# A change to a kernel

A Trainium2 kernel in raw Bass. Each change is traced through the code before it is run; then its result is given, and at the end why.

## The inputs

From the reference program:

~~~python
kernel_name = 'mk_hybrid_d2_jaxref_r8_c39de5'
~~~

The reference program's inputs, by name, type and shape:

~~~text
L0_attn_a_x: float32 [1, 2048, 128]
L0_attn_a_qkv_w: float32 [384, 128]
L0_attn_a_qkv_b: float32 [384]
L0_attn_a_out_w: float32 [128, 128]
L0_attn_a_out_b: float32 [128]
L0_attn_b_wq: float32 [128, 128]
L0_attn_b_bq: float32 [128]
L0_attn_b_wk: float32 [32, 128]
L0_attn_b_bk: float32 [32]
L0_attn_b_wv: float32 [32, 128]
L0_attn_b_bv: float32 [32]
L0_attn_b_wo: float32 [128, 128]
L0_attn_b_bo: float32 [128]
L0_ffn_Wq: float32 [128, 512]
L0_ffn_Wk: float32 [128, 512]
L0_ffn_Wv: float32 [128, 512]
L0_ffn_Wqa: float32 [128, 64]
L0_ffn_Wqb: float32 [64, 512]
L0_ffn_Wka: float32 [128, 64]
L0_ffn_Wkb: float32 [64, 512]
L0_ffn_Wg1a: float32 [128, 16]
L0_ffn_Wg1b: float32 [16, 512]
L0_ffn_bg1: float32 [512]
L0_ffn_Wg2a: float32 [128, 16]
L0_ffn_Wg2b: float32 [16, 512]
L0_ffn_bg2: float32 [512]
L0_ffn_We: float32 [128, 4]
L0_ffn_Wga: float32 [128, 64]
L0_ffn_Wgb: float32 [64, 512]
L0_ffn_norm_w: float32 [64]
L0_ffn_Wo: float32 [512, 128]
L1_attn_a_in_proj_w: float32 [128, 512]
L1_attn_a_conv_w: float32 [256, 1, 4]
L1_attn_a_conv_b: float32 [256]
L1_attn_a_x_proj_w: float32 [256, 40]
L1_attn_a_dt_proj_w: float32 [8, 256]
L1_attn_a_dt_proj_b: float32 [256]
L1_attn_a_A_log: float32 [256, 16]
L1_attn_a_Dparam: float32 [256]
L1_attn_a_out_proj_w: float32 [256, 128]
L1_attn_b_p20_decay_log: float32 [64]
L1_attn_b_p20_theta: float32 [64]
L1_attn_b_ctrl_W: float32 [128, 544]
L1_attn_b_ctrl_b: float32 [544]
L1_attn_b_p20c_W: float32 [128, 384]
L1_attn_b_qconv_w: float32 [128, 4]
L1_attn_b_kconv_w: float32 [128, 4]
L1_attn_b_vconv_w: float32 [128, 4]
L1_attn_b_mnorm_scale: float32 [8]
L1_attn_b_vnorm_scale: float32 [128]
L1_attn_b_ramp_logit: float32 [128]
L1_attn_b_out_W: float32 [256, 128]
L1_attn_b_out_b: float32 [128]
L1_ffn_gate_w: float32 [8, 128]
L1_ffn_gate_bias: float32 [8]
L1_ffn_w1: float32 [8, 128, 128]
L1_ffn_w3: float32 [8, 128, 128]
L1_ffn_w2: float32 [8, 128, 128]
L1_ffn_sw1: float32 [256, 128]
L1_ffn_sw3: float32 [256, 128]
L1_ffn_sw2: float32 [128, 256]
~~~

## The kernel

This version passes the check below. Parts that the changes do not touch are left out, as marked.

~~~python
import math
from contextlib import ExitStack
import concourse.bass as bass
from concourse import mybir
F32 = mybir.dt.float32
BF16 = mybir.dt.bfloat16
ALU = mybir.AluOpType
ACT = mybir.ActivationFunctionType
AX = mybir.AxisListType
N = 2048
D = 128
NT = N // 128
# ... lines 13 to 18 left out
    def inc(self):
        self.made += 1
        return self.sem, self.step
class Queue:
    def __init__(self, engine):
        self.engine, self.past = engine, {}
    def wait_ge(self, signal, n):
        if n > 0 and self.past.get(signal, 0) < n:
            self.past[signal] = n
            if n > signal.given:
                self.engine.wait_ge(signal.sem, (n - signal.given) * signal.step)
# ... lines 30 to 38 left out
    def signals(self, names, step=1):
        return [Signal(self, n + self.uid(), step) for n in names.split()]
# ... lines 41 to 55 left out
        for signals in groups:
# ... lines 57 to 65 left out
def blk(b):
    return slice(b * 512, (b + 1) * 512)
def tile(t):
    return slice(t * 128, (t + 1) * 128)
class LayerNorm:
    def __init__(self, g, mem, banks, x_in=(), pool_from=NB, first=0, ready=None, unread=None, space=None):
        sb = lambda n, s: mem.enter_context(g.nc.sbuf_tensor(f"{n}{g.uid()}", s, F32))
        self.g, self.banks, self.x_in, self.pool_from = g, banks, x_in, pool_from
# ... lines 74 to 81 left out
        self.signals = [Signal(g, n + g.uid(), 1, k) for n, k in given.items()]
# ... lines 83 to 106 left out
        queue, engine, scaled = (g.pool, g.nc.gpsimd, self.scaled_on_pool) if on_pool else (g.dve, g.nc.vector, self.scaled)
# ... lines 108 to 154 left out
    def __init__(self, banks, uses, readers, after=None):
        self.banks, self.uses, self.readers, self.after = banks, uses, readers, after
        self.at = {use: i for i, use in enumerate(uses)}
    def bank(self, u, t):
        return self.banks[self.at[u, t] % len(self.banks)]
# ... lines 160 to 185 left out
def attention(g, w, weights_in, x_in=(), beside=None):
    nc, pe, dve, act, pool, sp = g.nc, g.pe, g.dve, g.act, g.pool, g.sp
    with ExitStack() as mem:
        norm = LayerNorm(g, mem, g.ps[4:8], x_in)
        sb = lambda n, s, d=F32: mem.enter_context(nc.sbuf_tensor(f"{n}{g.uid()}", s, d))
# ... lines 191 to 218 left out
        sums_added, sums_spread, outs_spread, halves_added, sums_inverted, normalised, o_projected, x_added = late
        units = [(0, 0)] + [(1, b) for b in range(NB)] + [(0, b) for b in range(1, NB)]
        half_of = lambda x, k: slice(64 * x, 64 * x + k)
# ... lines 222 to 235 left out
        def bank(*use):
            return Eb[at[use] % 3]
        def bank_read(*use):
            i = at[use] - 3
            if i < 0:
                return (bias_made, 1) if i == -3 else (v_copied, NB)
            what, n, x = uses[i]
            return (exped, 2 * n + x + 1) if what == "exp" else (max_copied, n + 1)
# ... lines 244 to 250 left out
        def on_pe():
# ... lines 252 to 269 left out
            def subtract(n, a):
                pe.wait_ge(choice_made, 4)
                pe.wait_ge((high, mid)[a], n + 1)
                nc.tensor.matmul(unit_bank(n)[:, :], minus[:, :], part[:, n, a, :], start=False, stop=True, skip_group_check=True).then_inc(*subtracted.inc())
# ... lines 274 to 290 left out
            def scores(m, x):
# ... lines 292 to 302 left out
                nc.tensor.matmul(Mb[m % 2][:, blk(x)], Q[p % 2][half_of(x, ROWS), tile(t)], K[p % 2][half_of(x, ROWS), blk(b)], start=True, stop=True).then_inc(*scored.inc())
            def scores_T(n, x):
# ... lines 305 to 307 left out
                pe.wait_ge(*bank_read("exp", n, x))
                nc.tensor.matmul(bank("exp", n, x)[:, :], K[p % 2][half_of(x, ROWS + PARTS), tile(t)], Q[p % 2][half_of(x, ROWS + PARTS), blk(j)],
                                 start=True, stop=True).then_inc(*scored_T.inc())
            def turn_max(s):
                pe.wait_ge(max_split, 4 * (s + 1))
                pe.wait_ge(*bank_read("turn", s, 0))
                nc.tensor.matmul(bank("turn", s, 0)[0:8 * PARTS, 0:128], nparts[:, :, :, :].rearrange("p x r t -> p (x r t)"), g.ident_bf[:, :],
                                 start=True, stop=True).then_inc(*max_turned.inc())
            def values(n, c):
                s, t = n // STAGE, n % STAGE
                cols = slice(256 * c, 256 * c + 256)
                pe.wait_ge(v_copied, NB)
                pe.wait_ge(evacuated, s)
                pe.wait_ge(exped, 2 * (n + 2))
                for x in range(2):
                    for k in range(2):
                        group = 32 * (2 * x + k)
                        i = nc.tensor.matmul(PVb[group:group + VD, cols], V[:, t + k, 2 * (s // NB) + x, :], PT[:, (n + k) % RING, x, cols],
                                             start=(t == 0 and c == 0), stop=(t == STAGE - 2), skip_group_check=True)
                i.then_inc(*valued.inc())
# ... lines 328 to 342 left out
            def make_outs(c):
                s, cols = STAGES - 1, slice(256 * c, 256 * c + 256)
                pe.wait_ge(x_added, 2 * (LAST - 1) + c + 1)
# ... lines 346 to 348 left out
            def project(j, c):
# ... lines 350 to 353 left out
                pe.wait_ge(x_added, 2 * (j - 1) + c + 1)
# ... lines 355 to 412 left out
        def on_dve():
# ... lines 414 to 460 left out
            def add_x(j, c):
# ... lines 462 to 464 left out
                nc.vector.tensor_tensor(x, x, g.ps[2 + c][:, 256:512].rearrange("p (t f) -> p t f", t=2), ALU.add).then_inc(*x_added.inc())
# ... lines 466 to 481 left out
        def on_act():
# ... lines 483 to 501 left out
            def fill_keys(i):
                nc.scalar.copy(K[i][:, :], g.ones_col[:, :].broadcast_to([128, N])).then_inc(*cleared.inc())
# ... lines 504 to 625 left out
        def on_sp():
# ... lines 627 to 637 left out
            def load_keys(loaded, p):
                for x in range(2):
                    h, r = 2 * p + x, 64 * x
                    for rows, parts in ((slice(r, r + 24), 3), (slice(r + 24, r + 40), 2), (slice(r + 40, r + 48), 1)):
                        nc.sync.dma_start(K[p % 2][rows, :], ks[0:parts, bass.ts(h, HD), :]).then_inc(*loaded.inc())
# ... lines 643 to 651 left out
            for s in range(STAGES):
                p = s // NB + 1
                send_negmax(s)
                if s == 0:
# ... lines 656 to 660 left out
                    load_queries(load_q[1], 1, slice(0, N))
# ... lines 662 to 664 left out
                if NB < s < STAGES - NB and s % NB in (1, 2):
# ... lines 666 to 668 left out
                    else:
                        load_queries(load_q[p % 2], p, slice(0, N))
# ... lines 671 to 675 left out
        on_dve()
        on_act()
        g.rest(x_added)
        g.close(early, dmas, main, late, norm.signals, beside.signals if beside else ())
FH, DK = 8, 64
NEXP = 4
# ... lines 682 to 688 stand in the diff
ENTRY_USES = (("turned", 0), ("glow", 0), ("low", 0), ("g0", 0), ("g1", 0), ("mask", 0), ("v", 0), ("klow", 0), ("q2", 0), ("same", 0), ("turned", 1),
              ("cum0", 0), ("cum1", 0), ("glow", 1), ("low", 1), ("k1", 0), ("q1", 0), ("g0", 1), ("g1", 1), ("rows", 0), ("gp", 0), ("logit", 1),
              ("tk1", 0), ("tq1", 0), ("tk0", 0), ("tq0", 0))
def gla_ffn(g, w, weights_in, normed=0):
    nc, pe, dve, act, pool = g.nc, g.pe, g.dve, g.act, g.pool
    with ExitStack() as mem:
# ... lines 695 to 702 stand in the diff
        half, half_dense = sb("half_mask", [128, NT, NEXP, 8]), sb("half_dense", [128, 4, 8])
        eh_rows = sb("exp_half_rows", [64, KD])
        falling = sb("falling", [128, 1, NEXP])
        tri_s = sb("same_expert_tri", [128, NT, 128], BF16)
        cum_s = sb("same_expert_cum", [128, NT, 128])
        two = lambda n, s: [sb(f"{n}{i}", s) for i in range(2)]
        gate, sg = two("out_gateT", [128, 4, 128]), sb("gate_sigmoid", [128, 512])
        v_t, vm = two("v_tile", [128, FH, DK]), two("v_experts", [128, FH, NEXP, DK])
        qg, kg = sb("q_decayed", [128, 2, KD]), two("k_decayed", [128, 2, KD])
        qT, kT = two("q_decayedT", [128, 2, 4, 128]), two("k_decayedT", [128, 2, 4, 128])
        eh = two("exp_second_half", [128, 4, ST])
# ... lines 714 to 716 left out
        sA, sB = sb("scores_dense", [128, 2, 4, 128]), sb("scores_expert", [128, 2, 4, 128])
        SS, U = sb("state_middle", [128, 4, ST, DK]), sb("state_end", [128, 4, ST, DK])
        dec = sb("state_decay", [128, 4, ST])
        qm = sb("q_experts", [128, NEXP, 4, 128])
        o_t, o_q = sb("outT_tile", [128, 4, 128]), sb("out_square", [128, 4, 128])
        hv = lambda ap: ap.rearrange("p (h e) -> p h e", h=FH)
        flat = lambda ap: ap[:, :, :].rearrange("p y t -> p (y t)")
        bc = lambda ap: ap.unsqueeze(2).broadcast_to([128, FH, DK])
        half_of = lambda x: slice(64 * x, 64 * x + 64)
        up = lambda ap: ap.unsqueeze(2).broadcast_to([128, ap.shape[1], NEXP])
        Abank, Obank, Dbank = g.ps[3:5], g.ps[5:7], g.ps[7]
# ... lines 728 to 734 stand in the diff
        gate_projected, gate_exped, gate_logged, gate_sigmoid, gate_made = s_gate
        s_gates = g.signals("gate_logits abs_made gate_exp gate_log gates_made cums_made exp_cums halves_made halves_exped halves_turned second_kept")
        gate_logits, abs_made, gate_exp, gate_log, gates_made, cums_made, exp_cums, halves_made, halves_exped, halves_turned, second_kept = s_gates
        s_keys = g.signals("v_made v_copied v_masked k_low k_steps k_exped k_made k_decayed q_low q_kept q_expert q_made q_dense")
        v_made, v_copied, v_masked, k_low, k_steps, k_exped, k_made, k_decayed, q_low, q_kept, q_expert, q_made, q_dense = s_keys
        s_turn = g.signals("k1_turned k1T k0_turned k0T q1_turned q1T q0_turned q0T")
        k1_turned, k1T, k0_turned, k0T, q1_turned, q1T, q0_turned, q0T = s_turn
        s_out = g.signals("decay_made decayed scored scores_masked scores_added experts_spread q_masked out_made out_copied kv_made kv_dense state_added")
        decay_made, decayed, scored, scores_masked, scores_added, experts_spread, q_masked, out_made, out_copied, kv_made, kv_dense, state_added = s_out
        s_end = g.signals("squared gated sums_made sums_log rms_made normalised projected x_added")
        squared, gated, sums_made, sums_log, rms_made, normalised, projected, x_added = s_end
        readers = dict(g0=(gates_made, 2, 1), g1=(gates_made, 2, 2), v=(v_copied, 1, 1), klow=(k_steps, 7, 2), rs=(sums_log, 1, 1), gp=(gate_made, 1, 1),
                       cum0=(exp_cums, 2, 1), cum1=(exp_cums, 2, 2), rows=(halves_exped, 1, 1), out=(x_added, 1, 1), k1=(k_decayed, 1, 1),
                       q2=(q_kept, 1, 1), tk1=(k1T, 1, 1), q1=(q_dense, 1, 1), tk0=(k0T, 1, 1), tq1=(q1T, 1, 1), tq0=(q0T, 1, 1),
                       turned=(norm.copied, 1, 1), low=(low_copied, 1, 1), glow=(gates_copied, 1, 1), mask=(mask_copied, 1, 1), same=(same_masked, 1, 1),
                       logit=(routed, 2, ROUTED_FIRST))
        uses = []
        for t in range(NT):
            tile_uses = [(u, t + USES_AHEAD.get(u, 1)) for u in TILE_USES if t + USES_AHEAD.get(u, 1) < NT]
            if t in LATE_MASKS:
                tile_uses = tile_uses[:-1] + [("mask", LATE_MASKS[t]), tile_uses[-1], ("same", LATE_MASKS[t])]
# ... lines 756 to 761 left out
        bank, bank_read = lambda u, t: part(u, t).bank(u, t), lambda u, t: part(u, t).before(u, t)
        norm.banks = [bank("turned", b) for b in range(NB)]
        gate_bank = lambda t: entry.bank("gp", 0) if t == 0 else Dbank
        first_logits = lambda b: logits[:, 0:EARLY, :] if b == 0 else bank("logit", b)[:, 0:4 * NEXP].rearrange("p (t e) -> p t e", e=NEXP)
        unused = next(k for k in range(3) if ring.banks[k] is not bank("rs", NT - 1) and ring.banks[k] is not bank("out", NT - 1))
        def on_pool():
# ... lines 768 to 774 left out
            nc.gpsimd.memset(half[:, :, :, :], 0.0).then_inc(*masks_begun.inc())
            nc.gpsimd.memset(half_dense[:, :, :], 0.0).then_inc(*masks_begun.inc())
            pool.wait_ge(masks_begun, 2)
            nc.gpsimd.tensor_copy(half_dense[:, 3, 0:2], g.half_col[:, :]).then_inc(*masks_begun.inc())
            for e in range(NEXP):
                i = nc.gpsimd.memset(falling[:, :, e:e + 1], float(NEXP - e))
            i.then_inc(*masks_begun.inc())
            pool.wait_ge(norm.scaled, 4)
            nc.gpsimd.memset(selR[:, :, :], 0.0).then_inc(*constants.inc())
            nc.gpsimd.memset(head_ones[:, :, :], 1.0).then_inc(*constants.inc())
            nc.gpsimd.memset(eh[1][:, :, :], 1.0).then_inc(*zeroed.inc())
            pool.wait_ge(constants, 5)
            nc.gpsimd.affine_select(out=selR[:, :, :], in_=selR[:, :, :], compare_op=ALU.not_equal, fill=1.0, base=0,
                                    pattern=[[-1, NEXP], [0, 128]], channel_multiplier=1).then_inc(*constants.inc())
            nc.gpsimd.affine_select(out=head_ones[:, 0, :], in_=head_ones[:, 0, :], compare_op=ALU.is_ge, fill=0.0, base=63,
# ... lines 790 to 799 stand in the diff
                pool.wait_ge(routed, ROUTED_FIRST if t < EARLY else ROUTED)
                pool.wait_ge(kv_dense, t - 1)
                for e in range(NEXP):
                    i = nc.gpsimd.tensor_scalar(vm[q][:, :, e, :], v_t[q][:, :, :], mask[:, t, e:e + 1], 1.0, ALU.mult, ALU.mult)
                i.then_inc(*v_masked.inc())
            def decay_state(t):
                pool.wait_ge(decay_made, t + 1)
                pool.wait_ge(state_added, 3 * t)
                pool.wait_ge(out_made, t)
                nc.gpsimd.tensor_tensor(SS[:, :, :, :].rearrange("p r s e -> p (r s) e"), U[:, :, :, :].rearrange("p r s e -> p (r s) e"),
                                        dec[:, :, :].rearrange("p r s -> p (r s)").unsqueeze(2).broadcast_to([128, 4 * ST, DK]), ALU.mult).then_inc(*decayed.inc())
            def add_scores(t):
                pool.wait_ge(scores_masked, 4 * t + 4)
                nc.gpsimd.tensor_tensor(sA[:, :, :, :], sA[:, :, :, :], sB[:, :, :, :], ALU.add).then_inc(*scores_added.inc())
            def apply_gate(t):
                pool.wait_ge(squared, t + 1)
                pool.wait_ge(gate_made, t + 1)
# ... lines 817 to 819 left out
            pool.wait_ge(zeroed, 2)
# ... lines 821 to 828 left out
        def on_pe():
            def low_gates(b):
                pe.wait_ge(norm.copied, b + 1)
                pe.wait_ge(*bank_read("glow", b))
                nc.tensor.matmul(bank("glow", b)[0:113, :], w["Wa"][:, 128:241], g.xnT[:, blk(b)], start=True, stop=True).then_inc(*gates_low.inc())
            def low_rank(b):
                pe.wait_ge(*bank_read("low", b))
                nc.tensor.matmul(bank("low", b)[:, :], w["Wa"][:, 0:128], g.xnT[:, blk(b)], start=True, stop=True).then_inc(*low_made.inc())
            def route(b):
                if b > 0:
                    pe.wait_ge(*bank_read("logit", b))
# ... lines 840 to 842 left out
            def turn(b):
                pe.wait_ge(*bank_read("turned", b))
                norm.turn(b)
            def turn_mask(r, b):
                pe.wait_ge(routed, ROUTED_FIRST if b == 0 else ROUTED)
                pe.wait_ge(*r.before("mask", b))
                for c in range(4):
                    i = nc.tensor.transpose(r.bank("mask", b)[0:NEXP, tile(c)], mask[:, 4 * b + c, :], g.ident[:, :])
# ... lines 851 to 857 left out
            def gate_project(t):
                if t == 0:
                    pe.wait_ge(*entry.before("gp", 0))
                else:
                    pe.wait_ge(q_masked, t)
# ... lines 863 to 866 left out
            def gate_logit(t, k):
                u, r = f"g{k}", 64 + 32 * k
                pe.wait_ge(gates_copied, t // 4 + 1)
                pe.wait_ge(*bank_read(u, t))
                nc.tensor.matmul(bank(u, t)[:, :], a2T[r:r + 17, tile(t)], w["Wc"][r:r + 17, :], start=True, stop=True).then_inc(*gate_logits.inc())
            def values(t):
                pe.wait_ge(*bank_read("v", t))
                nc.tensor.matmul(bank("v", t)[:, :], g.xnT[:, tile(t)], w["Wp"][:, 1024:1536], start=True, stop=True).then_inc(*v_made.inc())
            def low_keys(t):
                pe.wait_ge(*bank_read("klow", t))
                pe.wait_ge(low_copied, t // 4 + 1)
                nc.tensor.matmul(bank("klow", t)[:, :], a1T[64:128, tile(t)], w["Wb"][64:128, :], start=True, stop=True).then_inc(*k_low.inc())
            def cumulate(t):
                pe.wait_ge(gates_made, 2 * t + 2)
                pe.wait_ge(same_masked, t // 4 + 1)
                for k, lhs in ((0, g.cum[:, :]), (1, cum_s[:, t, :])):
                    u = f"cum{k}"
                    pe.wait_ge(*bank_read(u, t))
                    nc.tensor.matmul(bank(u, t)[:, :], lhs, gk[t % 2][:, k, :], start=True, stop=True).then_inc(*cums_made.inc())
            def halves(t):
                pe.wait_ge(*bank_read("rows", t))
                pe.wait_ge(masks_begun, 3)
                nc.tensor.matmul(bank("rows", t)[0:32, :], half_dense[:, :, :].rearrange("p s x -> p (s x)"), gk[t % 2][:, 0, :], start=True, stop=True)
                nc.tensor.matmul(bank("rows", t)[32:64, :], half[:, t, :, :].rearrange("p s x -> p (s x)"), gk[t % 2][:, 1, :], start=True, stop=True).then_inc(*halves_made.inc())
            def turn_halves(t):
                pe.wait_ge(halves_exped, t + 1)
                pe.wait_ge(second_kept, t)
                pe.wait_ge(q_masked, t)
                pe.wait_ge(gate_made, t + 1 if t else 0)
                for r in range(4):
                    i = nc.tensor.transpose(Dbank[:, 256 + 64 * r:320 + 64 * r], eh_rows[:, tile(r)], g.ident[0:64, 0:64])
                i.then_inc(*halves_turned.inc())
            def keys(t):
                pe.wait_ge(*bank_read("k1", t))
                nc.tensor.matmul(bank("k1", t)[:, :], g.xnT[:, tile(t)], w["Wp"][:, 512:1024], start=True, stop=True).then_inc(*k_made.inc())
            def low_queries(t):
                pe.wait_ge(*bank_read("q2", t))
                nc.tensor.matmul(bank("q2", t)[:, :], a1T[0:64, tile(t)], w["Wb"][0:64, :], start=True, stop=True).then_inc(*q_low.inc())
            def queries(t):
                pe.wait_ge(*bank_read("q1", t))
                nc.tensor.matmul(bank("q1", t)[:, :], g.xnT[:, tile(t)], w["Wp"][:, 0:512], start=True, stop=True).then_inc(*q_made.inc())
            def turn_heads(u, t, src, k):
                pe.wait_ge(*bank_read(u, t))
# ... lines 910 to 912 left out
            def turn_k1(t):
                pe.wait_ge(k_steps, 7 * t + 7)
                turn_heads("tk1", t, kg[t % 2], 1).then_inc(*k1_turned.inc())
            def turn_k0(t):
                pe.wait_ge(k_decayed, t + 1)
                turn_heads("tk0", t, kg[t % 2], 0).then_inc(*k0_turned.inc())
            def turn_q1(t):
                pe.wait_ge(q_expert, t + 1)
                turn_heads("tq1", t, qg, 1).then_inc(*q1_turned.inc())
            def turn_q0(t):
                pe.wait_ge(q_dense, t + 1)
                turn_heads("tq0", t, qg, 0).then_inc(*q0_turned.inc())
            def scores(t, k):
# ... lines 926 to 928 left out
                for y in range(4):
                    for x in range(2):
                        if t == 0 and y == 0 and k == 0:
                            pe.wait_ge(*entry.last(3 + x))
                        if k == 0:
                            pe.wait_ge(state_added, 3 * (t - 1) + x + 1)
                        else:
                            pe.wait_ge(scores_masked, 4 * t + x + 1)
                        i = nc.tensor.matmul(Abank[x][:, tile(y)], kT[q][half_of(x), k, y, :], qT[q][half_of(x), k, y, :], start=True, stop=True)
# ... lines 938 to 968 stand in the diff
                for yy in range(2):
# ... lines 970 to 976 stand in the diff
                for h in range(4 * x, 4 * x + 4):
                    i = nc.tensor.matmul(Abank[x][half_of(h % 2), (h // 2 % 2) * 256:(h // 2 % 2) * 256 + 256], kg[t % 2][:, 1, h * DK:(h + 1) * DK], vm[t % 2][:, h, :, :],
# ... lines 979 to 988 stand in the diff
                pe.wait_ge(*bank_read("rs", t))
                nc.tensor.matmul(bank("rs", t)[:, :], head_ones[:, :, :].rearrange("p x e -> p (x e)"), flat(o_q), start=True, stop=True).then_inc(*sums_made.inc())
            def project(t):
                pe.wait_ge(normalised, t + 1)
                pe.wait_ge(*bank_read("out", t))
# ... lines 994 to 997 left out
            g.keep_busy(Dbank, 9)
# ... lines 999 to 1005 left out
            values(0)
# ... lines 1007 to 1010 left out
            g.keep_busy(Dbank, 7)
# ... lines 1012 to 1021 left out
            g.keep_busy(Dbank, 6)
            turn_halves(0)
            turn_k1(0)
            turn_q1(0)
            turn_k0(0)
            turn_q0(0)
            for t in range(NT):
                after = t + 1 < NT
                scores(t, 0)
# ... lines 1031 to 1056 stand in the diff
                    g.keep_busy(ring.banks[unused], 5)
                sum_squares(t)
                if not after:
                    g.keep_busy(ring.banks[unused], 8)
# ... lines 1061 to 1069 stand in the diff
                    turn_mask(ring, LATE_MASKS[t])
                project(t)
                if t in LATE_MASKS:
                    same_expert(ring, LATE_MASKS[t])
                if t == LATE_BLOCKS:
                    turn(2)
# ... lines 1076 to 1080 left out
        def on_dve():
# ... lines 1082 to 1087 left out
            def choose_experts(k, r):
# ... lines 1089 to 1099 left out
                nc.vector.tensor_scalar(rws[:, r], rw[:, r], DK ** -0.5, None, ALU.mult).then_inc(*routed.inc())
                nc.vector.tensor_tensor(mask[:, r, :], prob[:, r, :], up(rw[:, r]), ALU.is_equal).then_inc(*routed.inc())
                dve.wait_ge(routed, done + 8)
                dve.wait_ge(masks_begun, 4)
                nc.vector.tensor_tensor(mask[:, r, :], mask[:, r, :], falling[:, :, :].broadcast_to([128, r.stop - r.start, NEXP]), ALU.mult).then_inc(*routed.inc())
# ... lines 1105 to 1109 left out
                dve.wait_ge(masks_begun, 1)
# ... lines 1111 to 1118 left out
            def weigh_gate(t):
                dve.wait_ge(gate_sigmoid, t + 1)
                dve.wait_ge(gated, t - 1)
                nc.vector.scalar_tensor_tensor(flat(gate[t % 2]), gate_bank(t)[:, :], w["norm"], sg[:, :], ALU.mult, ALU.mult).then_inc(*gate_made.inc())
# ... lines 1123 to 1127 left out
            def subtract_max(t):
# ... lines 1129 to 1134 left out
                nc.vector.tensor_tensor(hv(kg[t % 2][:, 1, :]), hv(ps[:, :]), bc(ks1[:, :]), ALU.subtract).then_inc(*k_steps.inc())
            def normalise_keys(t):
                k, at_ = kg[t % 2], 7 * t
# ... lines 1138 to 1147 left out
                dve.wait_ge(exp_cums, 2 * t + 2)
                nc.vector.tensor_tensor(k[:, 1, :], k[:, 1, :], en[:, 1, :], ALU.mult).then_inc(*k_steps.inc())
            def decay_keys(t):
                dve.wait_ge(k_made, t + 1)
                dve.wait_ge(exp_cums, 2 * t + 1)
                dve.wait_ge(kv_dense, t - 1)
                nc.vector.tensor_tensor(kg[t % 2][:, 0, :], bank("k1", t)[:, :], en[:, 0, :], ALU.mult).then_inc(*k_decayed.inc())
            def expert_queries(t):
                dve.wait_ge(q_kept, t + 1)
                dve.wait_ge(exp_cums, 2 * t + 2)
                nc.vector.tensor_tensor(qg[:, 1, :], qg[:, 1, :], eg[:, 1, :], ALU.mult).then_inc(*q_expert.inc())
            def dense_queries(t):
                dve.wait_ge(q_made, t + 1)
                dve.wait_ge(q0_turned, t)
                nc.vector.scalar_tensor_tensor(qg[:, 0, :], bank("q1", t)[:, :], DK ** -0.5, eg[:, 0, :], ALU.mult, ALU.mult).then_inc(*q_dense.inc())
# ... lines 1163 to 1169 left out
            def mask_scores(t, k):
                dst, mt = ((sA, g.tri[:, :]), (sB, tri_s[:, t, :]))[k]
                for x in range(2):
                    dve.wait_ge(scored, 4 * t + 2 * k + x + 1)
                    dve.wait_ge(out_made, t)
                    nc.vector.tensor_tensor(dst[:, x, :, :], Abank[x][:, :].rearrange("p (h t) -> p h t", h=4),
                                            mt.unsqueeze(1).broadcast_to([128, 4, 128]), ALU.mult).then_inc(*scores_masked.inc())
            def mask_queries(t):
                dve.wait_ge(experts_spread, t + 1)
                dve.wait_ge(q1T, t + 1)
                dve.wait_ge(out_made, t)
                nc.vector.tensor_tensor(qm[:, :, :, :], qT[t % 2][:, 1, :, :].unsqueeze(1).broadcast_to([128, NEXP, 4, 128]),
                                        Dbank[:, :].rearrange("p (e t) -> p e t", e=NEXP).unsqueeze(2).broadcast_to([128, NEXP, 4, 128]), ALU.mult).then_inc(*q_masked.inc())
            def add_state(t, x):
                dve.wait_ge(kv_made, 2 * t + x + 1)
                dve.wait_ge(decayed, t + 1)
                nc.vector.tensor_tensor(U[:, 2 * x:2 * x + 2, 1:ST, :], SS[:, 2 * x:2 * x + 2, 1:ST, :],
# ... lines 1187 to 1193 stand in the diff
                nc.vector.tensor_tensor(flat(o_t), flat(o_t), flat(o_q), ALU.mult).then_inc(*normalised.inc())
            def add_x(t):
                dve.wait_ge(projected, t + 1)
                nc.vector.tensor_tensor(g.x_tok[:, t, :], g.x_tok[:, t, :], bank("out", t)[:, 0:128], ALU.add).then_inc(*x_added.inc())
            first, others = slice(0, EARLY), slice(EARLY, NT)
            norm.statistics(0)
# ... lines 1200 to 1218 left out
            dve.wait_ge(zeroed, 2)
            state_decay(0)
            for t in range(NT):
                after = t + 1 < NT
# ... lines 1223 to 1225 left out
                if after:
                    subtract_max(t + 1)
                    normalise_keys(t + 1)
                    expert_queries(t + 1)
                if t + 2 < NT:
                    finish_gates(t + 2)
# ... lines 1232 to 1243 stand in the diff
                    choose_experts(1, others)
                if t == LATE_BLOCKS:
                    highest_logit(2)
                    highest_logit(3)
                if t in LATE_MASKS:
                    mask_same(ring, LATE_MASKS[t])
        def on_act():
# ... lines 1251 to 1260 left out
            def copy_mask(r, b):
                act.wait_ge(mask_turned, b + 1)
                nc.scalar.copy(maskT[:, blk(b)], r.bank("mask", b)[0:NEXP, :]).then_inc(*mask_copied.inc())
            def sigmoid(t):
                act.wait_ge(gate_projected, t + 1)
                act.wait_ge(gate_made, t)
# ... lines 1267 to 1281 left out
            def copy_values(t):
                act.wait_ge(v_made, t + 1)
                act.wait_ge(kv_dense, t - 1)
                nc.scalar.copy(v_t[t % 2][:, :, :].rearrange("p h e -> p (h e)"), bank("v", t)[:, :]).then_inc(*v_copied.inc())
            def keep_queries(t):
# ... lines 1287 to 1289 left out
                nc.scalar.activation(qg[:, 1, :], bank("q2", t)[:, :], ACT.Copy, scale=rws[:, t:t + 1]).then_inc(*q_kept.inc())
            def exp_keys(t):
                act.wait_ge(k_steps, 7 * t + 2)
                nc.scalar.activation(kg[t % 2][:, 1, :], kg[t % 2][:, 1, :], ACT.Exp).then_inc(*k_exped.inc())
            def exp_cumulated(t):
                for k in range(2):
# ... lines 1296 to 1298 left out
                    nc.scalar.activation(en[:, k, :], bank(f"cum{k}", t)[:, :], ACT.Exp, scale=-1 / 16.0).then_inc(*exp_cums.inc())
            def exp_half(t):
                act.wait_ge(halves_made, t + 1)
                act.wait_ge(halves_turned, t)
                nc.scalar.activation(eh_rows[:, :], bank("rows", t)[0:64, :], ACT.Exp, scale=1 / 16.0).then_inc(*halves_exped.inc())
            def copy_k1T(t):
                act.wait_ge(k1_turned, t + 1)
                nc.scalar.copy(kT[t % 2][:, 1, :, :].rearrange("p r t -> p (r t)"), bank("tk1", t)[:, :]).then_inc(*k1T.inc())
            def copy_q1T(t):
                act.wait_ge(q1_turned, t + 1)
                nc.scalar.copy(qT[t % 2][:, 1, :, :].rearrange("p r t -> p (r t)"), bank("tq1", t)[:, :]).then_inc(*q1T.inc())
            def copy_k0T(t):
                act.wait_ge(k0_turned, t + 1)
                nc.scalar.copy(kT[t % 2][:, 0, :, :].rearrange("p r t -> p (r t)"), bank("tk0", t)[:, :]).then_inc(*k0T.inc())
            def copy_q0T(t):
                act.wait_ge(q0_turned, t + 1)
                nc.scalar.copy(qT[t % 2][:, 0, :, :].rearrange("p r t -> p (r t)"), bank("tq0", t)[:, :]).then_inc(*q0T.inc())
            def copy_out(t):
                act.wait_ge(out_made, t + 1)
                act.wait_ge(projected, t)
                for x in range(2):
                    nc.scalar.copy(o_t[:, 2 * x:2 * x + 2, :].rearrange("p y t -> p (y t)"), Obank[x][:, 0:256]).then_inc(*out_copied.inc())
# ... lines 1321 to 1324 left out
            def rms(t):
                act.wait_ge(sums_made, t + 1)
                nc.scalar.activation(flat(o_q), bank("rs", t)[:, :], ACT.Ln, bias=g.eps_ln[:, :], scale=1.0 / DK).then_inc(*sums_log.inc())
# ... lines 1328 to 1339 left out
            copy_values(0)
# ... lines 1341 to 1352 left out
            copy_q1T(0)
            copy_k0T(0)
            copy_q0T(0)
            sigmoid(0)
            for t in range(NT):
# ... lines 1358 to 1365 stand in the diff
                    gate_magnitude(t + 2)
                    softplus(t + 2)
                if after:
                    sigmoid(t + 1)
                if t == LATE_ROUTING:
# ... lines 1371 to 1374 left out
                if after:
# ... lines 1376 to 1391 left out
        g.rest(x_added)
        g.close(s_zero, norm.signals, s_front, s_gate, s_gates, s_keys, s_turn, s_out, s_end)
DI, NS, RANK, CONV = 256, 16, 8, 4
FIRST_USES, FRONT_USES = "v0 v1 xr d0 d1 p2 p3".split(), "v1 xr d0 d1".split()
OUT_AT = 7
def mamba(g, w, weights_in):
    nc, pe, dve, act, pool = g.nc, g.pe, g.dve, g.act, g.pool
    with ExitStack() as mem:
        sb = lambda n, s, d=F32: mem.enter_context(nc.sbuf_tensor(f"{n}{g.uid()}", s, d))
        two = lambda n, s: [sb(f"{n}{i}", s) for i in range(2)]
        xi, res = sb("conv_out", [128, 2, N]), sb("silu_res", [128, 2, N])
        dt, dtx = sb("dt", [128, 2, N]), sb("dt_x", [128, 2, N])
        taps, ones = sb("conv_taps", [128, 2, CONV, 128]), sb("ones_square", [128, 128])
        BC, pick, sel = sb("bc_parts", [96, N], BF16), sb("row_pick", [96, 2 * NS], BF16), sb("row_select", [96, 2 * NS, 128], BF16)
# ... lines 1406 to 1415 left out
        s_const = g.signals("constants selected diagonal_made spread_taps taps_made A_exped A_negated zeroed")
        constants, selected, diagonal_made, spread_taps, taps_made, A_exped, A_negated, zeroed = s_const
        s_front = g.signals("in_made conv_made read_out conv_silued res_silued rows_made rows_copied bc_rested mid_made mid_back low_made bc_low "
# ... lines 1419 to 1422 left out
        b_spread, c_spread, decay_made, c_copied, b_times_x, scanned, carried, c_times_state, summed, y_made, y_gated, last_product, last_gated, out_made, x_added = s_loop
# ... lines 1424 to 1434 left out
        bank, before = lambda u, b: part(u, b).bank(u, b), lambda u, b: part(u, b).before(u, b)
        unit_blk = lambda m: blk(m // NS)
        def on_pool():
            nc.gpsimd.memset(ones[:, :], 1.0).then_inc(*zeroed.inc())
            nc.gpsimd.memset(carry[:, :, :], 0.0).then_inc(*zeroed.inc())
# ... lines 1440 to 1492 left out
        def on_pe():
# ... lines 1494 to 1498 left out
            def convolve(b, c, taps_of):
# ... lines 1500 to 1503 left out
                for q in taps_of:
                    first = max(0, CONV - 1 - q - b * 512)
                    at = b * 512 + first - (CONV - 1 - q)
                    i = nc.tensor.matmul(bank(u, b)[:, first:512], taps[:, c, q, :], g.xnT[:, at:at + 512 - first], start=(q == CONV - 1), stop=(q == 0),
                                         skip_group_check=(b == 0))
                if q == 0:
                    i.then_inc(*conv_made.inc())
            def rows(b):
# ... lines 1512 to 1515 left out
                i.then_inc(*rows_made.inc())
# ... lines 1517 to 1538 left out
            def project_out(b):
# ... lines 1540 to 1544 left out
                i.then_inc(*out_made.inc())
            def project_last():
                b = NB - 1
                pe.wait_ge(*before("out", b))
                for c in range(2):
                    pe.wait_ge(last_gated, c + 1)
                    for t in range(4):
                        i = nc.tensor.matmul(bank("out", b)[:, tile(t)], y[b % 2][:, c, tile(t)], w["out_proj"][:, c, :], start=(c == 0 and t == 0), stop=(c == 1),
                                             skip_group_check=True)
                i.then_inc(*out_made.inc())
            pe.wait_ge(weights_in, weights_in.made)
            pe.wait_ge(zeroed, 1)
# ... lines 1557 to 1598 left out
        def on_dve():
# ... lines 1600 to 1636 left out
            def scan(m):
                n = m % NS
                dve.wait_ge(zeroed, 2)
# ... lines 1640 to 1645 left out
            def finish(b, c):
                dve.wait_ge(summed, 2 * NS * (b + 1) - 1 + c)
                dve.wait_ge(out_made, b - 1)
                nc.vector.scalar_tensor_tensor(y[b % 2][:, c, :], xi[:, c, blk(b)], w["Dp"][:, c:c + 1], Yb[c][:, :], ALU.mult, ALU.add).then_inc(*y_made.inc())
            def add_x(b):
                x = g.x_tok[:, 4 * b:4 * b + 4, :]
                dve.wait_ge(out_made, b + 1)
                nc.vector.tensor_tensor(x, x, bank("out", b).rearrange("p (t f) -> p t f", t=4), ALU.add).then_inc(*x_added.inc())
# ... lines 1654 to 1693 left out
        def on_act():
# ... lines 1695 to 1706 left out
            def copy_rows(b):
                act.wait_ge(rows_made, b + 1)
# ... lines 1709 to 1823 left out
def moe(g, w, weights_in, beside=None, store=None, normed=0, ahead=0):
    nc, pe, dve, act, pool = g.nc, g.pe, g.dve, g.act, g.pool
    with ExitStack() as mem:
        sb = lambda n, s, d=F32: mem.enter_context(nc.sbuf_tensor(f"{n}{g.uid()}", s, d))
# ... lines 1828 to 1839 left out
        constants, table_step = s_const = g.signals("constants table_step")
# ... lines 1841 to 1843 left out
        a_made, b_made, gate_spread, silued, hidden_made, hidden_gated, down_made, block_made, x_added = s_run
# ... lines 1845 to 1940 left out
        def on_dve():
# ... lines 1942 to 1990 left out
            def split():
                previous()
                dve.wait_ge(constants, EXPERTS + 1)
                nc.vector.tensor_copy(part(0), m1[:, :, :]).then_inc(*gates_split.inc())
                dve.wait_ge(gates_split, 1)
                nc.vector.tensor_tensor(m1[:, :, :], m1[:, :, :], part(0), ALU.subtract).then_inc(*gates_split.inc())
                dve.wait_ge(gates_split, 2)
                nc.vector.tensor_copy(part(1), m1[:, :, :]).then_inc(*gates_split.inc())
                dve.wait_ge(gates_split, 3)
                nc.vector.tensor_tensor(part(2), m1[:, :, :], part(1), ALU.subtract).then_inc(*gates_split.inc())
# ... lines 2001 to 2099 left out
        self.signals = g.signals("angle_step sines_made decays_made")
# ... lines 2101 to 2140 left out
        self.signals = g.signals("column_step")
# ... lines 2142 to 2208 left out
def delta(g, w, tables, decay_start, made, weights_in):
    nc = g.nc
    with ExitStack() as mem:
        sb = lambda n, s, d=F32: mem.enter_context(nc.sbuf_tensor(f"{n}{g.uid()}", s, d))
        bd, selk, constants = made.bd, made.selk, made.constants
# ... lines 2214 to 2221 left out
        KN, KB, QB = [spread_out(flat[:, 0:N + N // HD], HD + 1)], [spread_out(flat[:, 2 * N:3 * N], HD)], [spread_out(pad[:, 0:N], HD)]
# ... lines 2223 to 2228 left out
        S = [sb(f"state{i}", [128, 2, SEG, HD + 1]) for i in range(2)]
# ... lines 2230 to 2235 left out
        sb = lambda n, s: mem.enter_context(g.nc.sbuf_tensor(f"{n}{g.uid()}", s, F32))
        self.bd, self.selk = sb("head_ones", [128, HEADS, HD]), sb("key_select", [128, HD, HEADS, HD])
        self.swap, self.ones = sb("swap", [128, 128]), sb("ones", [128, 128])
        self.constants, = g.signals("constants")
def delta_constants(g, made):
    nc, pool = g.nc, g.pool
    swap, ones, bd, selk, constants = made.swap, made.ones, made.bd, made.selk, made.constants
# ... lines 2243 to 2261 left out
def delta_front(g, w, tables, r, weights_in, constants, swap, ones, npT, bd, selk, k, bv, dec, by_step, ramp, pad, KN, KB, QB):
    nc, pe, dve, act, pool = g.nc, g.pe, g.dve, g.act, g.pool
    with ExitStack() as mem:
        sb = lambda n, s, d=F32: mem.enter_context(nc.sbuf_tensor(f"{n}{g.uid()}", s, d))
        CT, ST, inv = (tables[:, i, :] for i in range(3))
# ... lines 2267 to 2292 left out
        rows = [(ap, home, i) for ap, home in ((keys_by_step, KB), (scaled_by_step, KN), (queries_by_step, QB)) for i in range(HD)]
# ... lines 2294 to 2534 left out
def delta_steps(g, w, selk, by_step, bv, dec, KN, KB, QB, S, ou, npT, ones, gt, base):
    nc, pe, dve, act, pool = g.nc, g.pe, g.dve, g.act, g.pool
    with ExitStack() as mem:
        sb = lambda n, s, d=F32: mem.enter_context(nc.sbuf_tensor(f"{n}{g.uid()}", s, d))
# ... lines 2539 to 2545 left out
        signals = g.signals("cleared start_made spread copied products predicted updates_made state_added decayed queried summed outs_copied base_made base_read gates_made gates_read")
        cleared, start_made, spread, copied, products, predicted, updates_made, state_added, decayed, queried, summed, outs_copied, base_made, base_read, gates_made, gates_read = signals
# ... lines 2548 to 2562 left out
        bank = lambda *use: g.ps[at[use] % 4]
        def bank_read(*use):
            i = at[use] - 4
            if i < 0:
                return copied, 0
            kind, n = uses[i]
            return (copied, copies_of(n)) if kind == "row" else (base_read, n + 1)
# ... lines 2570 to 2700 left out
        signals = g.signals("q_diagonal k_diagonal scale_made chain_made chained corrected summed squared norms_made norms_log norms_exp normalised projected base_weighed base_added gated x_added")
# ... lines 2702 to 2846 left out
def build(nc):
# ... lines 2848 to 2861 left out
    g.ones_row, rows = keep("ones_row", [1, 128]), keep("row_biases_sb", [128, 2 * D])
# ... lines 2863 to 2865 left out
    whole = nc.alloc_psum_tensor("banks", [128, 8 * 512], F32)
# ... lines 2867 to 2871 left out
    constants, cum_made, row_zeroed = g.signals("constants cum_made row_zeroed")
# ... lines 2873 to 2919 left out
    with ExitStack() as mem:
        tables = mem.enter_context(nc.sbuf_tensor("rotation_tables", [128, 3, N], F32))
# ... lines 2922 to 2929 left out
    def store(b):
        rows = out[0].rearrange("(t p) d -> p t d", p=128)
# ... lines 2932 to 2935 left out
def kernel(**a):
# ... lines 2937 to 2942 left out
    rows = [b[256:384], a["L0_attn_a_out_b"]]
# ... lines 2944 to 2983 left out
~~~

## The check

Each version is built for the chip and then run in the instruction-level simulator with its race detector on. The run must end, and the outputs must be finite and agree with the reference within bounds. A version can fail by a data race, a semaphore race, a deadlock, NaN or inf, wrong values, a read of memory that it has not written, or a refusal by the build. The simulator fills memory that was never written with NaN and refuses most reads of bytes that still belong to an earlier tile.

## Change 1, to the kernel above

~~~diff
--- before.py
+++ after.py
@@ -682,7 +682,7 @@
 KD = FH * DK
 ST = 1 + NEXP
 EARLY, ROUTED_FIRST, ROUTED = 4, 13, 30
-TILE_USES = "cum0 cum1 rows v q2 klow g0 g1 k1 q1 rs tk0 tq0 tk1 tq1 out".split()
+TILE_USES = "cum0 cum1 v rows q2 klow g0 g1 k1 q1 rs tk0 tq0 tk1 tq1 out".split()
 USES_AHEAD = dict(rs=0, out=0, g0=2, g1=2)
 LATE_BLOCKS, LATE_ROUTING = 0, 1
 LATE_MASKS = {2: 1, 3: 2, 4: 3}
@@ -695,8 +695,8 @@
         sb = lambda n, s, d=F32: mem.enter_context(nc.sbuf_tensor(f"{n}{g.uid()}", s, d))
         a1T, a2T = sb("low_rank_qk", [128, N]), sb("low_rank_gates", [128, N])
         ones_at, maskT = sb("bias_rows", [128, 1]), sb("expert_maskT", [NEXP, N])
-        maskR = sb("expert_mask_rows", [NEXP, N], BF16)
-        selR = sb("expert_select", [NEXP, NEXP, 128], BF16)
+        maskR = sb("expert_mask_rows", [128, N], BF16)
+        selR = sb("expert_select", [128, NEXP, 128], BF16)
         head_ones = sb("head_ones", [128, 2, DK])
         mask, prob = sb("expert_mask", [128, NT, NEXP]), sb("expert_prob", [128, NT, NEXP])
         rw, rws, et = sb("expert_weight", [128, NT]), sb("expert_weight_scaled", [128, NT]), sb("expert_tmp", [128, NT])
@@ -728,7 +728,7 @@
         logits = Dbank[:, 0:EARLY * NEXP].rearrange("p (t e) -> p t e", e=NEXP)
         turned_halves = Dbank[:, 256:512].rearrange("p (r s x) -> p r s x", r=4, x=8)[:, :, 8 - ST:8, :]
         norm = LayerNorm(g, mem, None, first=normed)
-        zeroed, constants, masks_begun = s_zero = g.signals("states_zeroed constants masks_begun")
+        zeroed, constants, masks_begun, rows_begun = s_zero = g.signals("states_zeroed constants masks_begun rows_begun")
         s_front = g.signals("low_made low_copied gates_low gates_copied logits_made routed logits_exped mask_turned mask_copied same_made same_masked rows_made")
         low_made, low_copied, gates_low, gates_copied, logits_made, routed, logits_exped, mask_turned, mask_copied, same_made, same_masked, rows_made = s_front
         s_gate = g.signals("gate_projected gate_exped gate_logged gate_sigmoid gate_made")
@@ -790,10 +790,12 @@
                                     pattern=[[0, DK]], channel_multiplier=-1).then_inc(*constants.inc())
             nc.gpsimd.affine_select(out=head_ones[:, 1, :], in_=head_ones[:, 1, :], compare_op=ALU.is_ge, fill=0.0, base=-64,
                                     pattern=[[0, DK]], channel_multiplier=1).then_inc(*constants.inc())
+            nc.gpsimd.memset(maskR[:, :], 0.0).then_inc(*rows_begun.inc())
             nc.gpsimd.memset(U[:, :, :, :], 0.0).then_inc(*zeroed.inc())
             def mask_rows(b):
                 pool.wait_ge(mask_copied, b + 1)
-                nc.gpsimd.tensor_copy(maskR[:, blk(b)], maskT[:, blk(b)]).then_inc(*rows_made.inc())
+                pool.wait_ge(rows_begun, 1)
+                nc.gpsimd.tensor_copy(maskR[0:NEXP, blk(b)], maskT[:, blk(b)]).then_inc(*rows_made.inc())
             def mask_values(t):
                 q = t % 2
                 pool.wait_ge(v_copied, t + 1)
@@ -938,31 +940,28 @@
                         if y == 3:
                             i.then_inc(*scored.inc())
             def spread_experts(t):
-                pe.wait_ge(state_added, 3 * t)
                 pe.wait_ge(second_kept, t + 1)
                 pe.wait_ge(routed, 2)
                 pe.wait_ge(rows_made, t // 4 + 1)
                 for e in range(NEXP):
                     i = nc.tensor.matmul(Dbank[:, tile(e)], selR[:, e, :], maskR[:, tile(t)], start=True, stop=True)
                 i.then_inc(*experts_spread.inc())
-            def inter(t, states):
+            def inter(t):
                 pe.wait_ge(decayed, t + 1)
                 pe.wait_ge(out_copied, 2 * t)
                 if t == 0:
                     pe.wait_ge(*entry.last(5))
                     pe.wait_ge(*entry.last(6))
-                for s in states:
+                for s in range(ST):
                     if s == 1:
                         pe.wait_ge(q_masked, t + 1)
                     for yy in range(2):
                         for p in range(2):
                             for x in range(2):
                                 y = 2 * yy + p
-                                i = nc.tensor.matmul(Obank[x][half_of(p), tile(yy)], SS[half_of(x), y, s, :],
+                                nc.tensor.matmul(Obank[x][half_of(p), tile(yy)], SS[half_of(x), y, s, :],
                                                      qT[t % 2][half_of(x), 0, y, :] if s == 0 else qm[half_of(x), s - 1, y, :], start=(s == 0 and yy == 0),
-                                                     stop=(s == ST - 1 and yy == 1), skip_group_check=True)
-                    if s == ST - 1:
-                        i.then_inc(*out_made.inc())
+                                                     stop=False, skip_group_check=True)
             def intra(t):
                 pe.wait_ge(scores_added, t + 1)
                 pe.wait_ge(v_copied, t + 1)
@@ -970,7 +969,8 @@
                     for x in range(2):
                         for p in range(2):
                             y = 2 * yy + p
-                            nc.tensor.matmul(Obank[x][half_of(p), tile(yy)], v_t[t % 2][:, 2 * y + x, :], sA[:, x, y, :], start=False, stop=False, skip_group_check=True)
+                            i = nc.tensor.matmul(Obank[x][half_of(p), tile(yy)], v_t[t % 2][:, 2 * y + x, :], sA[:, x, y, :], start=False, stop=(yy == 1), skip_group_check=True)
+                i.then_inc(*out_made.inc())
             def update(t, x):
                 pe.wait_ge(scores_masked, 4 * t + 3 + x)
                 pe.wait_ge(v_masked, t + 1)
@@ -979,10 +979,9 @@
                                          start=True, stop=True)
                 i.then_inc(*kv_made.inc())
             def update_dense(t):
-                pe.wait_ge(q_masked, t + 1)
-                pe.wait_ge(gate_made, min(t + 2, NT))
+                pe.wait_ge(state_added, 3 * t)
                 for h in range(FH):
-                    i = nc.tensor.matmul(Dbank[half_of(h % 2), (h // 2) * DK:(h // 2 + 1) * DK], kg[t % 2][:, 0, h * DK:(h + 1) * DK], v_t[t % 2][:, h, :], start=True, stop=True)
+                    i = nc.tensor.matmul(Obank[0][half_of(h % 2), 256 + (h // 2) * DK:256 + (h // 2 + 1) * DK], kg[t % 2][:, 0, h * DK:(h + 1) * DK], v_t[t % 2][:, h, :], start=True, stop=True)
                 i.then_inc(*kv_dense.inc())
             def sum_squares(t):
                 pe.wait_ge(squared, t + 1)
@@ -1031,26 +1030,25 @@
                 spread_experts(t)
                 if after:
                     cumulate(t + 1)
+                    values(t + 1)
                     halves(t + 1)
                 scores(t, 1)
                 if after:
-                    values(t + 1)
                     low_keys(t + 1)
                     low_queries(t + 1)
-                inter(t, (0,))
-                if after:
                     gate_project(t + 1)
                 if t + 2 < NT:
                     gate_logit(t + 2, 0)
                     gate_logit(t + 2, 1)
+                inter(t)
                 if not after:
                     pe.wait_ge(*ring.last(unused))
                     g.keep_busy(ring.banks[unused], 15)
                 intra(t)
-                inter(t, (1, 2, 3, 4))
                 if after:
                     update(t, 0)
                     update(t, 1)
+                    update_dense(t)
                     keys(t + 1)
                     queries(t + 1)
                 if not after:
@@ -1061,9 +1059,7 @@
                 if after:
                     turn_k0(t + 1)
                     turn_q0(t + 1)
-                if after:
                     turn_halves(t + 1)
-                    update_dense(t)
                     turn_k1(t + 1)
                     turn_q1(t + 1)
                 if t in LATE_MASKS:
@@ -1187,7 +1183,7 @@
                                         Abank[x][:, :].rearrange("p (r x e) -> p r x e", r=2, x=NEXP), ALU.add).then_inc(*state_added.inc())
             def add_state_dense(t):
                 dve.wait_ge(kv_dense, t + 1)
-                nc.vector.tensor_tensor(U[:, :, 0, :], SS[:, :, 0, :], Dbank[:, 0:256].rearrange("p (r e) -> p r e", r=4), ALU.add).then_inc(*state_added.inc())
+                nc.vector.tensor_tensor(U[:, :, 0, :], SS[:, :, 0, :], Obank[0][:, 256:512].rearrange("p (r e) -> p r e", r=4), ALU.add).then_inc(*state_added.inc())
             def normalise(t):
                 dve.wait_ge(rms_made, t + 1)
                 dve.wait_ge(gated, t + 1)
@@ -1232,12 +1228,12 @@
                 if after:
                     add_state(t, 0)
                     add_state(t, 1)
+                    add_state_dense(t)
                     decay_keys(t + 1)
                     dense_queries(t + 1)
                     weigh_gate(t + 1)
                 normalise(t)
                 if after:
-                    add_state_dense(t)
                     state_decay(t + 1)
                 add_x(t)
                 if t == LATE_ROUTING:
@@ -1358,8 +1354,8 @@
                 after = t + 1 < NT
                 if after:
                     exp_cumulated(t + 1)
+                    copy_values(t + 1)
                     exp_half(t + 1)
-                    copy_values(t + 1)
                     keep_queries(t + 1)
                     exp_keys(t + 1)
                 if t + 2 < NT:
~~~

### Trace

1. Diff, in order.
 - `TILE_USES`: `v` moves ahead of `rows` in the ring order.
 - `maskR`, `selR`: 4 partitions become 128.
 - New signal `rows_begun`; Pool memset of `maskR`; `mask_rows` waits for it and copies into rows 0:4.
 - `spread_experts`: loses `state_added, 3 * t`.
 - `inter(t)`: all five states in one call, `stop=False`, no increment. `intra` gains `stop=(yy == 1)` and `out_made`.
 - `update_dense`: target moves from `Dbank[:, 0:256]` to `Obank[0][:, 256:512]`; waits for `q_masked` and `gate_made` give way to `state_added, 3 * t`.
 - PE loop: `values` before `halves`, whole `inter` before `intra`, `update_dense` after `update`.
 - DVE: `add_state_dense` reads the new place and runs after `add_state(t, 1)`.
 - ACT: `copy_values` before `exp_half`.

2. Ring order. A tile's uses for t+1 start cum0, cum1, v, rows, q2, klow, and PE issues `cumulate`, `values`, `halves`, `low_keys`, `low_queries`. Over the three ring banks, counted from cum0's, these are slots 0, 1, 2, 0, 1, 2. So rows waits for cum0's reader (`exp_cums` 2(t+1)+1), q2 for cum1's, klow for `v_copied`, g0 for `halves_exped`. PE issues klow before q2; they take different slots and each names its own earlier reader, so no overwrite follows. Where tile t-1's uses end in `out`, v(t+1) waits for the use three back, out(t-1), that is `x_added`. In a late-mask tile the tail is mask, out, same, so v waits for `same_masked`, produced in the previous DVE trip.

3. Can `halves(t+1)`, now needing `exp_cums` before `scores(t, 1)`, stall for ever? ACT opens its trip with `exp_cumulated(t + 1)`, needing the cums PE has just issued. Its other waits (lines 1296 to 1298) are left out; the printed readers of `en` and `eg` for tile t (`decay_keys(t)`, `dense_queries(t)`, `expert_queries(t)`, `normalise_keys(t)`) all run in DVE's trip t-1. ACT then does `copy_values(t+1)`: `v_made` was issued by PE, and `kv_dense, t` comes from `update_dense(t-1)`. Then `exp_half` takes `halves_made`. The order matches PE's order, with no cycle in the printed lines. For t=0 the entry table is unchanged; for t=15 there are no ahead uses.

4. `maskR` rows 4 to 127 are now contracted by `selR`. Could they be NaN? `memset(maskR[:, :], 0.0)` covers 128 x 2048, and `memset(selR[:, :, :], 0.0)` covers all partitions of its tensor. The `affine_select` value is p - e, so 1.0 lands only where p = e in 0..3, and 0 stays elsewhere. Result for expert e: row e of the mask plus 124 products 0 x 0. The Trainium skill's GPSIMD page says consecutive Pool instructions are no barrier between cores; `pool.wait_ge(rows_begun, 1)` stands between memset and copy. PE waits for `rows_made`, whose copies follow that wait, so the memset is ordered too. The change leaves the count of `constants` alone. Free bytes per partition do not grow, because the allocator reserved them on all partitions already.

5. Removed wait in `spread_experts`. It guarded the DVE read of `Dbank[:, 0:256]` by `add_state_dense(t-1)`, which no longer reads Dbank. Other Dbank readers before the spread: the kept halves (`second_kept, t + 1`), the gate reads (`turn_halves(t)` waited for `gate_made, t + 1`), `mask_queries(t-1)` (`q_masked, t` in both `gate_project(t)` and `turn_halves(t)`), and before the first spread the reads of `logits` (`routed, 2`). `state_decay(t)`'s body is left out, yet it follows `add_state_dense(t-1)` on DVE in both versions, so the old wait did not cover it either. Closed.

6. `out_made` moves to the last matmul of `intra`. The Trainium skill's TensorE page says matmuls complete in program order, so the count covers `inter(t)` and `intra(t)`. Users: `mask_scores` (sA, sB), `mask_queries` (qm), `decay_state` (SS), `copy_out`. All readers guarded precede that increment. `inter` writes after `out_copied, 2 * t`. `decayed, t + 1` needs only `state_added, 3t`, `decay_made` and `out_made, t`, all from earlier work.

7. Accumulation bits in Obank[0]. `inter` s=0, yy=0 uses `start=True` and clears both halves' bits in turn; tile(1) at s=0 finds clear bits and overwrites; states 1 to 4 and `intra` add. `update_dense(t)` then starts eight groups in columns 256 to 511. By the PSUM page of the Trainium skill a start clears bits over the bank, not data, so the finished outT in 0:256 stays. No more additions to it come, since `intra(t)` is earlier on PE. The next `inter(t+1)` start likewise keeps data in 256:512. Last stops: `intra` sets `stop` at yy=1 for each x and p, in the same pattern as the old s=4, yy=1.

8. Reuse of columns 256:512. `update_dense(t+1)` waits for `state_added, 3(t+1)`: two `add_state` and one dense add for each tile up to t, so value 3 before t=1 and 45 before t=15 would be asked (the last call is t=14, asking 42). The read is over by then. Source operands: `kg[t%2][:, 0]` ordered by `turn_k0`'s `k_decayed` wait, `v_t` by `intra`'s `v_copied`; rewrites wait for `kv_dense` t-1.

9. Does `copy_out(t)` on ACT, reading `Obank[0][:, 0:256]`, collide with PE writing `Obank[0][:, 256:512]`? Nothing orders them: `update_dense` has no `out_copied` wait. On silicon this is a same bank, same quadrant overlap. Bytes are disjoint. The base has the same form: `turn_halves(t+1)` fills Dbank 256:512 and `update_dense(t)` follows at once into Dbank 0:256. Its waits on `q_masked` and `gate_made` were already met by `turn_halves`, so the reader of the turned halves was unordered with those writes. That version passes, so the check evidently orders such pairs by bytes. The suspicion remains as residual risk only.

10. DVE order: `add_state` 0, 1, dense keeps the state_added count 3t+1, 3t+2, 3t+3; PE issues `update` 0, 1, dense in the same order before anything waiting on DVE's later steps. `keys` and `queries` come after, matching `decay_keys` and `dense_queries`. No cycle.

11. Weighing: ordering, bits, masks and ring all close. The riskiest access is the dense update in Obank[0] beside `copy_out`; disjoint columns close it by bytes, and `state_added` and `decayed` close its reuse. The forecast is a pass, with a bank conflict as the leading alternative.

Verdict before the run: it passes the check (chance of passing: 77 in 100).

### Result

The version failed with a data race.

~~~text
PsumBankConflict: PSUM bank conflict (core 0): Activation READ(banks) and the earlier PE WRITE(banks) both use PSUM bank 5, partitions 0-31, and nothing orders them: the earlier instruction is PE instruction #4437 and engine Activation is only synchronized with PE instructions through #4422.
Prior Instruction I-11341 :  PE Matmult out=[dt.float32@banks_set+3008:[[4096, 64], [1, 64]]] in=[dt.float32@v_tile0_128_set+384:[[512, 128], [1, 64]], dt.float32@k_decayed0_133_set+384:[[1024, 128], [1, 64]]] start_tensor_calc=True stop_tensor_calc=True tile_size=(128, 64) tile_position=(0, 0) 
Current Instruction I-14931 : ACT TensorCopy wait:S[out_made_221]>=1 out=[dt.float32@outT_tile_153_set:[[512, 128], [1, 256]]] in=[dt.float32@banks_set+2560:[[4096, 128], [1, 256]]]  update:S[out_copied_222]++1
~~~

## Trying a fix

Step 9 found this. Bank 5 is Obank[0]; 3008 - 2560 = 448 is head 6 of update_dense(0). #4422 is intra(0)'s last matmul, #4437 comes fifteen later. The dense write needs the wait on copy_out's first increment, out_copied 2 * t + 1, to keep its new place.

~~~diff
--- before.py
+++ after.py
@@ -980,4 +980,5 @@
                 i.then_inc(*kv_made.inc())
             def update_dense(t):
+                pe.wait_ge(out_copied, 2 * t + 1)
                 pe.wait_ge(state_added, 3 * t)
                 for h in range(FH):
~~~

The wait puts all eight dense writes after ACT's read of bank 5, and kv_dense then puts DVE's read after it too; decayed holds back inter(t + 1). A deadlock is the new risk, since copy_out's place on ACT is left out. But sum_squares(t) already needed that copy, and keys and queries, the only steps between, likely feed nothing ahead of it. A second hidden conflict weighs more. Chance of passing: 84 in 100.

The patched version passed the check.

The run confirms that the wait closes the reported conflict without a deadlock; the patched version was not run on a chip. It cures the fault and gives up overlap: the dense writes, and `keys` and `queries` behind them, now wait for the first half of `copy_out(t)`. The forecast's "`sum_squares(t)` already needed that copy" guesses at left-out lines, since what raises `squared` is not printed.

## Why change 1 failed

The deciding rule, from the message, is that conflicts go by bank and partitions, not by bytes. The PSUM page of the Trainium skill agrees: quadrant and bank, disjoint columns included. A chip can be harmed: a TensorE write that overlaps a ScalarE read raises `PSUM_COLLISION` and can corrupt the read. Whether the two overlap in time there was not tested. Before the change, tile-loop writes to `Obank[0]` were behind `out_copied, 2 * t` in `inter`.

The trace in hindsight. Step 9 named the exact pair and the missing wait, then dropped it: "the check evidently orders such pairs by bytes". That rested on an analogy with `turn_halves(t+1)` and the old `update_dense(t)` in `Dbank`. The analogy was unproved: the body that raises `second_kept` is not printed, and on DVE `state_decay(t + 1)` follows `add_state_dense(t)`, which waits for `kv_dense`. Nothing printed shows an unordered reader there. For `copy_out` both sides are printed in full.

Step 11 repeats the error with "disjoint columns close it by bytes".

No step set `add_state_dense(t)` on DVE beside `copy_out(t)` on ACT. Both read `Obank[0]`, and in the failing version nothing printed orders them. The PSUM page counts read against read as a collision too. In the patched version the new wait precedes the matmul that raises `kv_dense`, so the DVE read comes after ACT's read of that bank as well.

To carry over. When a change moves a matmul output into spare columns of a PSUM bank, list every other engine's access to that bank and quadrant and find what orders each, directly or through a chain of waits, since disjoint columns order nothing. A resemblance to passing code whose reader is not printed closes no such pair.
